# A change to a kernel

A Trainium2 kernel in raw Bass. Each change is traced through the code before it is run; then its result is given, and at the end why.

## The inputs

From the reference program:

~~~python
kernel_name = 'mk_seq_preln_d1_jaxref_r8_c5e590'
~~~

The reference program's inputs, by name, type and shape:

~~~text
L0_attn_x: float32 [8, 256, 256]
L0_attn_wq: float32 [256, 16, 128]
L0_attn_wk: float32 [256, 16, 128]
L0_attn_wv: float32 [256, 16, 128]
L0_attn_wo: float32 [16, 128, 256]
L0_ffn_gate_w: float32 [8, 256]
L0_ffn_w1: float32 [8, 256, 176]
L0_ffn_w3: float32 [8, 256, 176]
L0_ffn_w2: float32 [8, 176, 256]
L0_ffn_sw1: float32 [256, 352]
L0_ffn_sw3: float32 [256, 352]
L0_ffn_sw2: float32 [352, 256]
~~~

## The kernel

This version passes the check below. Parts that the changes do not touch are left out, as marked.

~~~python
from contextlib import ExitStack
import itertools
import numpy as np
import concourse.bass as bass
from concourse import mybir
F32 = mybir.dt.float32
F32R = mybir.dt.float32r
I32 = mybir.dt.int32
ALU = mybir.AluOpType
ACT = mybir.ActivationFunctionType
AX = mybir.AxisListType
P = 128
B, S, D = 8, 256, 256
N, H = 16, 128
# ... lines 15 to 19 left out
E, I = 8, 176
# ... lines 21 to 56 left out
def build(nc, x, wq, wk, wv, wo, gate_w, w1, w3, w2, sw1, sw3, sw2, cos_t, sin_t, mask_t, ident_t,
          order_t, base_t, own_t, route_t, plan_t, zero_t, out):
    ctx = ExitStack()
    with ctx:
# ... lines 61 to 135 left out
        before, behind = (route[:, a * E * E:(a + 1) * E * E].rearrange("p (i j) -> p i j", i=E) for a in range(2))
# ... lines 137 to 216 left out
        xnt_ps = sem("xnt_ps")
        xnt_hi = sem("xnt_hi")
        xnt_lo = sem("xnt_lo")
        resid_done = sem("resid_done")
        v_ps = sem("v_ps")
# ... lines 222 to 224 left out
        rope_mul = sem("rope_mul")
# ... lines 226 to 385 left out
        FIRST, LAST = 0, B - 1
# ... lines 387 to 405 left out
        def _(sp):
# ... lines 407 to 488 left out
            for g in range(G):
# ... lines 490 to 494 left out
                if g == G - 1:
                    sp.wait_ge(rope_mul, B * N)
# ... lines 497 to 538 left out
            out_t = out.rearrange("b (s p) d -> p (b s) d", p=P)
            for t in range(NT):
                if t < BY_POOL:
                    sp.wait_ge(fin_done, t + 1)
                else:
                    sp.wait_ge(ys_add, t + 1)
                sp.dma_start(out_t[:, t:t + 1, :], resid[:, t:t + 1, :]).then_inc(stored, 16)
            sp.wait_ge(stored, 16 * NT)
        @block.tensor
        def _(pe):
            def three(out, lhs, rhs, start, stop, more=False):
                for n, (a, b) in enumerate(((1, 0), (0, 0), (0, 1))):
                    mm = pe.matmul(out, lhs[a], rhs[b], start=start and n == 0, stop=stop and n == 2,
                                   skip_group_check=more)
                return mm
            def transpose_xn(b):
                pe.wait_ge(xn_done, b + 1)
                for c in range(DC):
                    for t in range(ST):
                        mm = pe.transpose(p_qk[0][:, c, t * P:(t + 1) * P],
                                          xn[:, t, c * P:(c + 1) * P], ident[:, :])
                mm.then_inc(xnt_ps, 1)
            def project(h, parts=(0, 1), first=False):
                for m in parts:
                    for c in range(DC):
                        if first and m == 0:
                            pe.wait_ge((first_lo, xnt_lo)[c], 1)
                            wait_pieces(pe, c + 1)
                        w = [wqk(m, b, h // GH, c, h % GH) for b in range(2)]
                        mm = three(p_qk[h % 2][:, m, :], w, [xnt[b][:, c] for b in range(2)],
                                   c == 0, c == DC - 1)
                if parts[-1] == 1:
                    mm.then_inc(qk_ps, 1)
            def values(unit, c, into=p_v):
                g, t = unit // 2, unit % 2
                mm = three(into[:, :], [xnt[b][:, c, t * P:(t + 1) * P] for b in range(2)],
                           [wvs(b, g)[:, c] for b in range(2)], c == 0, c == DC - 1)
                if c == DC - 1:
                    mm.then_inc(v_ps, 1)
            def scores(j):
                h, a = j % N, j % 2
                if j < WHOLE:
                    pe.wait_ge(rope_add, j + 1)
                else:
                    pe.wait_ge(qkt_lo, j + 1 - WHOLE)
                pe.matmul(p_s[a][:, 0, 0:P], roped[:, a, 0, 0:P], roped[:, a, 1, 0:P], start=True, stop=True)
                if j < WHOLE:
                    mm = pe.matmul(p_s[a][:, 1, :], roped[:, a, 0, P:2 * P], roped[:, a, 1, :], start=True, stop=True)
                else:
                    mm = three(p_s[a][:, 1, :], [qkt[a][b][:, 0, P:2 * P] for b in range(2)],
                               [qkt[a][b][:, 1, :] for b in range(2)], True, True)
                mm.then_inc(s_ps, 1)
            def transpose_probs(h):
                for k in range(3):
                    mm = pe.transpose(p_t[:, k, :], prob[h % 2][:, k * P:(k + 1) * P], ident[:, :])
                mm.then_inc(pt_ps, 1)
            def attend(h):
                g, cols = h // GH % 2, slice(h % GH * H, (h % GH + 1) * H)
                three(p_o[:, h % 2, :], [vbuf[g][b][:, cols] for b in range(2)],
                      [pts[b][:, :, :] for b in range(2)], True, False)
                pe.matmul(p_o[:, h % 2, P:2 * P], v_late[g][:, cols], pt_late[:, :], start=False,
                          stop=True).then_inc(o_ps, 1)
            def output(h):
                for t in range(ST):
                    mm = three(p_y[:, t, :], [att[h % 2][b][:, t * P:(t + 1) * P] for b in range(2)],
                               [wos(b)[:, h, :] for b in range(2)], h == 0 and t == 0,
                               h == N - 1 and t == ST - 1, more=True)
                mm.then_inc(y_ps, 1)
            def sequence(b):
                j0 = b * N
                soon = int(b is LAST)
                for h in range(12 if b is LAST else N):
                    pe.wait_ge(prob_done, j0 + h + 1)
                    transpose_probs(h)
                    if b is not LAST or h + 2 < N:
                        if b is not FIRST:
                            if h + soon == 6:
                                pe.wait_ge(xt2_cp, b)
                            if h + soon == 7:
                                pe.wait_ge(logit_done, b)
# ... lines 619 to 634 stand in the diff
                            return
                        if h % 4 == 0:
                            pe.wait_ge(v_hi, b * 8 + 2 + h // 2)
                        if h % 4 == 2:
                            pe.wait_ge(v_lo, b * 4 + 2 + h // 4)
                        if b is FIRST and h == 0:
                            pe.wait_ge(v_lo, 1)
                        if b is FIRST and h in (0, 1, 4, 5, 8, 9):
# ... lines 643 to 651 stand in the diff
                    pe.wait_ge(pt_lo, j0 + h + 1)
                    if h % GH == 0:
                        pe.wait_ge(v_lo, b * 4 + h // GH + 1)
                        pe.wait_ge(v_hi, b * 8 + 2 * (h // GH) + 2)
                    attend(h)
                    if b is not FIRST and h + soon == 10:
                        pe.wait_ge(max_done[1], j0 + h + 3)
                        ranks(b, soon)
                    if h >= 1 or b is not FIRST:
                        pe.wait_ge(o_lo, j0 + h)
                        if h == 1:
                            wait(pe, resid_done, b)
                        if b is FIRST and h % 2 == 1:
                            wait_pieces(pe, pieces_for("output", h - 1))
                        output((h - 1) % N)
                    if b is not FIRST and h + soon == 4:
                        pe.wait_ge(max_done[1], j0 + h + 3)
                        turn_rows(b, soon)
            def closing():
                j0 = LAST * N
                def probs(h):
                    pe.wait_ge(prob_done, j0 + h + 1)
                    transpose_probs(h)
                def attended(h):
                    pe.wait_ge(pt_lo, j0 + h + 1)
                    attend(h)
                def finished(h):
                    pe.wait_ge(o_lo, j0 + h + 1)
                    output(h)
                probs(12)
                scores(j0 + 14)
                up_s(0, 0)
                pe.wait_ge(v_lo, B * G)
                pe.wait_ge(v_hi, B * 2 * G)
                attended(12)
                finished(11)
                probs(13)
                up_s(0, 1)
                scores(j0 + 15)
                attended(13)
                finished(12)
                probs(14)
                up_s(1, 0)
                up_s(1, 1)
                attended(14)
                finished(13)
                probs(15)
                up_s(2, 0)
                finished(14)
                attended(15)
                up_s(2, 1)
                up_s(3, 0)
                finished(15)
            def turn_rows(n, a):
                pe.wait_ge(xn2_done, n)
                for t in range(ST):
                    for c in range(DC):
                        mm = pe.transpose(p_turn[a][:, t * DC + c, :], xn2[:, t, c * P:(c + 1) * P], ident[:, :])
                mm.then_inc(xt2_ps, 1)
            def gate_scores(n, a):
                pe.wait_ge(xt2_cp, n)
                for t in range(ST):
                    for c in range(DC):
                        mm = pe.matmul(p_gate[a][:, t, :], xt2[:, t * DC + c, :], gate_t[:, c, :], start=c == 0,
                                       stop=c == DC - 1)
                mm.then_inc(gate_ps, 1)
            def ranks(n, a):
                pe.wait_ge(routed, (n - 1) * RP + 5)
                pe.wait_ge(logit_done, n)
                pe.matmul(p_rank[a], order[:, 0, :], member[:, 0:ST * E], start=True, stop=False, skip_group_check=True)
                pe.matmul(p_rest[a], order[:, 1, :], member[:, :].rearrange("p (t e) -> p t e", e=E)[:, 0:3:2, :],
                          start=False, stop=True, skip_group_check=True).then_inc(rank_ps, 1)
            def up_s(t, u):
                if u == 0:
                    pe.wait_ge(xs_lo, t + 1)
                    if t == 0:
                        pe.wait_ge(rope_mul, B * N - 1)
                        pe.wait_ge(ups_in, 16)
                    elif t == 1:
                        pe.wait_ge(v_hi, B * 2 * G)
# ... lines 732 to 739 left out
                elif t == 0:
                    pe.wait_ge(rope_mul, B * N)
# ... lines 742 to 840 left out
            project(0, first=True)
            project(1)
# ... lines 843 to 847 left out
            for h in range(2):
                scores(h)
                pe.wait_ge(rope_mul, h + 1)
                wait_pieces(pe, 6)
                project(h + 2)
# ... lines 853 to 911 left out
        def _(dve):
# ... lines 913 to 939 left out
            def rope_sines(h):
# ... lines 941 to 945 left out
                op.then_inc(rope_mul, 1)
# ... lines 947 to 964 left out
            def xnt_low(b):
                dve.wait_ge(xnt_hi, b + 1)
                nc.vector.tensor_tensor(xnt[1][:, :, :], p_qk[0][:, :, :], xnt[0][:, :, :],
                                        ALU.subtract).then_inc(xnt_lo, 1)
# ... lines 969 to 1030 left out
            def closing():
# ... lines 1032 to 1045 left out
                dve.wait_ge(rope_mul, B * N)
# ... lines 1047 to 1230 left out
            for c, (ready, done) in enumerate(((first_hi, first_lo), (xnt_hi, xnt_lo))):
# ... lines 1232 to 1244 left out
            dve.wait_ge(rope_mul, 1)
# ... lines 1246 to 1287 left out
                    add_s(j + 2)
                if j >= 1:
                    low_e(j - 1)
                if j == TURN - 1:
                    rows_norm(B, LAST)
                if j == GATE + 1:
                    compare(B)
                if j == GATE + 3:
                    rows_rank(B)
                if j == RANK:
                    places(B, 2)
                if j == RANK + 1:
                    reduce_both(B)
                if j in range(RANK + 2, RANK + 9):
                    plan_tiles(1, j - RANK - 2)
                if j == NF:
                    dve.wait_ge(th_done, 1)
                    nc.vector.tensor_scalar(wtop[:, 0, :], th, 0.5, 0.5, ALU.mult, ALU.add)
                    nc.vector.tensor_scalar(wtop[:, 1, :], th, -0.5, 0.5, ALU.mult, ALU.add).then_inc(wtop_done, 1)
            low_e(NJ - 1)
            mult_s(S1)
            for t in range(S1 + 1, NT):
                if t + 1 < NT:
                    rows_low(t + 1)
                mult_s(t)
                low_s(t - 1)
                if t > S1 + 1:
                    add_s(t - 2)
                if t == BY_POOL:
                    dve.wait_ge(wtop_done, 1)
                if t >= BY_POOL:
                    finish_first(t)
                if BY_POOL <= t < NT - 1:
                    finish_second(t)
            low_s(NT - 1)
            finish_second(NT - 1)
            add_s(NT - 2)
            add_s(NT - 1)
        @block.scalar
        def _(act):
            def split_hi(n):
                _, seen = pieces[n]
                if n == NATT:
                    wait_pieces(act, NATT)
                if n >= NATT + 2:
                    act.wait_ge(kept[n % 2], kept_count(n - NATT - 2))
                act.wait_ge(staged[slot_of(n)], staged_count[n])
                for view, hi, lo in seen:
                    op = nc.scalar.copy(hi, view(stage[:, slot_of(n), :]))
                op.then_inc(w_hi, 1)
            def values_hi(unit, out=p_v):
                dst = (vbuf[unit // 2 % 2][0], v_late[unit // 2 % 2])[unit % 2]
                nc.scalar.copy(dst[:, :], out[:, :]).then_inc(v_hi, 1)
            def qkt_high(h):
                a = h % 2
                nc.scalar.copy(qkt[a][0][:, :, :], roped[:, a]).then_inc(qkt_hi, 1)
            def exps(j, h):
                a = h % 2
                for t, c in ((0, slice(0, P)), (1, slice(P, 3 * P))):
                    act.wait_ge(max_done[t], j + 1)
                    nc.scalar.activation(prob[a][:, c], prob[a][:, c], ACT.Exp, bias=bias[:, a, t:t + 1], scale=-1.0,
                                         accum_out=rsum[:, a, t:t + 1]).then_inc(exp_done[t], 1)
            def normalise(h):
                a = h % 2
                nc.scalar.activation(prob[a][:, 0:P], prob[a][:, 0:P], ACT.Copy, scale=rinv[:, a, 0:1])
                nc.scalar.activation(prob[a][:, P:3 * P], prob[a][:, P:3 * P], ACT.Copy,
                                     scale=rinv[:, a, 1:2]).then_inc(prob_done, 1)
            def xnt_high(b):
                act.wait_ge(xnt_ps, b + 1)
                nc.scalar.copy(xnt[0][:, :, :], p_qk[0][:, :, :]).then_inc(xnt_hi, 1)
            def sequence(b):
                j0 = b * N
                soon = int(b is LAST)
                for h in range(12 if b is LAST else N):
                    act.wait_ge(pt_ps, j0 + h + 1)
                    nc.scalar.copy(pt_late[:, :], p_t[:, 2, :])
                    nc.scalar.copy(pts[0][:, :, :], p_t[:, 0:2, :]).then_inc(pt_hi, 1)
                    if (b is not LAST or h + 3 < N) and j0 + h + 3 >= WHOLE:
                        act.wait_ge(rope_add, j0 + h + 4)
                        qkt_high((h + 3) % N)
# ... lines 1368 to 1377 stand in the diff
                        act.wait_ge(v_ps, b * 8 + 3 + h // 2)
                        values_hi((2 + h // 2) % 8)
                    act.wait_ge(o_ps, j0 + h + 1)
                    nc.scalar.copy(att[h % 2][0][:, :], p_o[:, h % 2, :]).then_inc(o_hi, 1)
                    if b is not FIRST:
                        if h + soon == 4:
                            rows_turned(b, soon)
                        if h + soon == 5:
                            logits(b, soon)
                    for n in split_now(b, h):
                        split_hi(n)
                    if b is FIRST and h == 9:
                        act.wait_ge(order_in, 16)
                        nc.scalar.copy(order[:, :, :], xt2[:, 0:2, :]).then_inc(order_set, 1)
            def closing():
                j0 = LAST * N
                def probs_high(h):
                    act.wait_ge(pt_ps, j0 + h + 1)
                    nc.scalar.copy(pt_late[:, :], p_t[:, 2, :])
                    nc.scalar.copy(pts[0][:, :, :], p_t[:, 0:2, :]).then_inc(pt_hi, 1)
                def scaled_by(h):
                    act.wait_ge(inv_done, j0 + h + 1)
                    normalise(h)
                def attended(h):
                    act.wait_ge(o_ps, j0 + h + 1)
                    nc.scalar.copy(att[h % 2][0][:, :], p_o[:, h % 2, :]).then_inc(o_hi, 1)
                probs_high(12)
                scaled_by(13)
                act.wait_ge(rope_add, j0 + 16)
                qkt_high(15)
                exps(j0 + 14, 14)
                attended(12)
                probs_high(13)
                rows_high(1)
                scaled_by(14)
                exps(j0 + 15, 15)
                attended(13)
                rows_high(2)
                probs_high(14)
                scaled_by(15)
                attended(14)
                rows_high(3)
                probs_high(15)
                silu_s(0)
                attended(15)
                silu_s(1)
            def rows_turned(n, a):
                act.wait_ge(xt2_ps, n)
                nc.scalar.copy(xt2[:, :, :], p_turn[a][:, :, :]).then_inc(xt2_cp, 1)
            def logits(n, a):
                act.wait_ge(gate_ps, n)
                nc.scalar.copy(pair[:, 1, :], p_gate[a].rearrange("p t e -> p (t e)")).then_inc(logit_done, 1)
            def rows_high(t):
                act.wait_ge(xs_in[t % XSLOTS], 16 * (t // XSLOTS + 1))
                if t == 0:
                    act.wait_ge(qk_ps, B * N)
                    act.wait_ge(v_ps, B * 2 * G)
                if t >= 2:
                    act.wait_ge(us_ps, 2 * t - 2)
                nc.scalar.copy(xs_t[0][:, t % 2], xs_slot[t % XSLOTS]).then_inc(xs_hi, 1)
            def silu_s(t):
                act.wait_ge(us_ps, 2 * t + 1)
                if t in (2, 3):
                    act.wait_ge(as_ps, t - 1)
                nc.scalar.activation(acts_s[:, t % 2, :], p_us(t, 0)[:, 0:UW], ACT.Silu).then_inc(sil_s_done, 1)
            def high_s(t):
                act.wait_ge(as_ps, t + 1)
                if t == 1:
                    act.wait_ge(o_ps, B * N)
                for lo, hi, r in ((0, SB - 1, P), (SB - 1, SB, S_TAIL)):
                    op = nc.scalar.copy(act_s[t % 2][0][0:r, lo:hi, :], p_as[t % 2][0:r, lo:hi, :])
                op.then_inc(as_hi, 1)
            def high_x(j):
                act.wait_ge(xe_ps, j + 1)
                nc.scalar.copy(xe_t[0][:, j % 2], p_xe[:, 0:DC, :]).then_inc(xe_hi, 1)
            def silu_e(j):
                act.wait_ge(ue_ps, j + 1)
                nc.scalar.activation(acts_e[:, j % 2, 0:I], p_ue[j % 2][:, 0:I], ACT.Silu).then_inc(sil_e_done, 1)
            def high_e(j):
                act.wait_ge(ae_ps, j + 1)
# ... lines 1458 to 1543 left out
        def _(pool):
# ... lines 1545 to 1553 left out
            def sequence(b):
                j0 = b * N
                soon = int(b is LAST)
                for h in range(13 if b is LAST else N):
                    if b is not LAST or h + 3 < N - 1:
                        pool.wait_ge(rope_mul, j0 + h + 4)
# ... lines 1560 to 1679 left out
            pool.wait_ge(rope_mul, 2)
# ... lines 1681 to 1683 left out
            pool.wait_ge(rope_mul, 3)
# ... lines 1685 to 1767 left out
~~~

## The check

Each version is built for the chip and then run in the instruction-level simulator with its race detector on. The run must end, and the outputs must be finite and agree with the reference within bounds. A version can fail by a data race, a semaphore race, a deadlock, NaN or inf, wrong values, a read of memory that it has not written, or a refusal by the build. The simulator fills memory that was never written with NaN and refuses most reads of bytes that still belong to an earlier tile.

## Change 1, to the kernel above

~~~diff
--- before.py
+++ after.py
@@ -619,16 +619,22 @@
                             if h + soon == 12:
                                 pe.wait_ge(place_done, 2 * b)
                     if b is not LAST or h + 4 < N:
-                        if h == 12:
-                            pe.wait_ge(xnt_lo, b + 2)
                         if b is FIRST and h in (0, 2, 4, 6, 8, 10):
                             wait_pieces(pe, pieces_for("heads", h))
-                        pe.wait_ge(rope_mul, j0 + h + 3)
-                        project((h + 4) % N, (0,))
+                        if h != 12:
+                            pe.wait_ge(rope_mul, j0 + h + 3)
+                            project((h + 4) % N, (0,))
                     if b is not LAST or h + 2 < N:
                         scores(j0 + h + 2)
                     if b is not LAST or h + 4 < N:
-                        project((h + 4) % N, (1,))
+                        if h == 12:
+                            pe.wait_ge(xnt_lo, b + 2)
+                            project(0)
+                        else:
+                            project((h + 4) % N, (1,))
+                    if h == 11 and b is not LAST:
+                        pe.wait_ge(rope_mul, j0 + 15)
+                        transpose_xn(b + 1)
                     unit = (2 + h // 2) % (2 * G)
                     def half_values():
                         if b is LAST and unit < 2:
@@ -643,9 +649,6 @@
                             wait_pieces(pe, pieces_for("values", h))
                         values(unit, h % 2)
                     half_values()
-                    if h == 11 and b is not LAST:
-                        pe.wait_ge(rope_mul, j0 + 15)
-                        transpose_xn(b + 1)
                     if b is not FIRST and h + soon == 5:
                         pe.wait_ge(max_done[1], j0 + h + 3)
                         gate_scores(b, soon)
@@ -1368,10 +1371,10 @@
                     if b is not LAST or h + 1 < N:
                         act.wait_ge(inv_done, j0 + h + 2)
                         normalise((h + 1) % N)
+                    if h == 11 and b is not LAST:
+                        xnt_high(b + 1)
                     if b is not LAST or h + 2 < N:
                         exps(j0 + h + 2, (h + 2) % N)
-                    if h == 11 and b is not LAST:
-                        xnt_high(b + 1)
                     if b is LAST and h == 11:
                         rows_high(0)
                     if h % 2 == 1 and (b is not LAST or h < 12):
~~~

### Trace

1. The hunks in order.
 - PE, before scores: at h == 12 the waits `xnt_lo >= b + 2` and `rope_mul >= j0 + h + 3` and the part 0 projection are skipped. This touches p_qk[0].
 - PE, after scores: at h == 12 it waits for xnt_lo, then runs `project(0)` with both parts.
 - PE: `rope_mul >= j0 + 15` and `transpose_xn(b + 1)` at h == 11 move from after `half_values()` to before it. This touches p_qk[0], xn, xnt_ps, and by order xnt and the values PSUM.
 - ACT: `xnt_high(b + 1)` at h == 11 moves before `exps`. This touches xnt[0], xnt_hi and prob.

2. Does project(0) at h = 12 lose a wait? The removed wait is rope_mul >= j0 + 15. PE already passed `pe.wait_ge(rope_mul, j0 + 15)` at h = 11 of the same b, and the counter rises by one per head. Head 14 is the last user of p_qk[0] before the transpose, and count j0 + 15 covers it. Covered.

3. Are p_qk[0] and xnt ready for project(0)? `xnt_low` reads p_qk[0] and xnt[0] and increments xnt_lo. For sequence b + 1 the count is b + 2, which is the value PE awaits. xnt_low itself waits for xnt_hi >= b + 2, so ACT's copy is finished too. With parts (0, 1) the call increments qk_ps once, as the split calls did. Scores for head 14 now precede it and use roped and qkt, not p_qk[0]. This step closes on xnt_lo.

4. Does the transpose hit p_qk[0] while head 14 is read, or disturb head 15? At h = 11, project(15) writes p_qk[15 % 2] = p_qk[1], both parts before the transpose. Head 14 was projected at h = 10, and its multiplication is covered by rope_mul j0 + 15. The transpose's own target is free.

5. What does values at h = 11 read? For b = 0, h = 11, unit = (2 + 5) % 8 = 7 and the call is values(7, 1). Its operands are `xnt[b][:, c, t * P:(t + 1) * P]`, with c = 1 and t = 1: columns 128 to 255 of xnt[0][:, 1] and xnt[1][:, 1], holding sequence 0. The early return is for b LAST and unit < 2, so it does not apply. ACT's wait at h = 11, v_ps >= b * 8 + 3 + 5 = 8, confirms that this is the eighth unit of sequence 0. Units 0 and 1 of the next sequence begin at h = 12.

6. Who overwrites those bytes? `xnt_high(1)` waits xnt_ps >= 2 and runs `nc.scalar.copy(xnt[0][:, :, :], p_qk[0][:, :, :])`, all of xnt[0]. Before the change, transpose_xn(1) followed values(7, 1) on PE. The Trainium skill's TensorE page says matmuls start and complete in program order, so xnt_ps then implied that the reads were over. Now xnt_ps is incremented by the last transpose, ahead of values(7, 1). Reaching 2 says nothing about those three matmuls.

7. Does another wait on ACT order them? In ACT's h = 11 trip, the waits before xnt_high are pt_ps >= 12, rope_add >= 15, inv_done >= 13 and xnt_ps >= 2. pt_ps 12 comes from transpose_probs(11), earlier than values on PE. inv_done 13 concerns head 12, whose scores PE issued at h = 10. The wait on v_ps >= 8, which values(7, 1) would satisfy, comes after xnt_high and exps, and o_ps >= 12 later still. The DVE lines behind inv_done are left out. However, a DVE wait for v_hi of unit 7 there could not be met, because values_hi(7) follows on ACT. No printed edge orders the read before the write.

8. Middle and last trips: for b = 3 the same pair appears with xnt_ps 5 and v_ps 32. For b = 7 the guard `b is not LAST` excludes both, so the fault occurs at b = 0 to 6. DVE's xnt_low, which waits only on xnt_hi as printed, similarly overwrites xnt[1], the second operand.

9. Could moving xnt_high before exps lock the engines? ACT now waits for PE's transpose, which needs rope_mul 15, before it runs exps for head 13. Head 14's projection was issued at h = 10. Whether DVE puts its rope work behind exp_done of head 13 stands in lines left out. The printed lines show no cycle: ACT needs no v_ps before xnt_high, and DVE can do head 13's maximum independently.

10. Operand shapes and engines are unchanged and no storage is added. The certain defect is the unordered overwrite of xnt[0], and of xnt[1] after it, against values(7, 1) at h = 11 of sequence 0. The race detector should report it before any comparison of values, so a data race is the forecast; a cycle through unseen DVE order is a weaker possibility.

Verdict before the run: it fails with a data race (chance of passing: 4 in 100).

### Result

The version failed with a data race.

~~~text
RaceCondition: Single-core race (core 0)
WRITE(xnt_hi) without proper synchronization with prior op READ(xnt_hi) which is PE instruction #449, but this WRITE is only synchronized with PE instructions through #446.
Prior Instruction I-1436 :  PE Matmult out=[dt.float32@bank2_set:[[512, 128], [1, 512]]] in=[dt.float32r@w_lo_set+11776:[[16384, 128], [1, 512]], dt.float32r@xnt_hi_set+384:[[512, 128], [1, 128]]] start_tensor_calc=False stop_tensor_calc=True tile_size=(128, 128) tile_position=(0, 0)  update:S[v_ps]++1
Current Instruction I-12314 : ACT TensorCopy wait:S[xnt_ps]>=2 out=[dt.float32r@xnt_hi_set:[[512, 128], [1, 512]]] in=[dt.float32@bank0_set:[[512, 128], [1, 512]]]  update:S[xnt_hi]++1
~~~

## Trying a fix

Steps 5 and 6 found it: PE #449, reading xnt_hi_set+384, is the last matmul of values(7, 1); ACT I-12314 waits only xnt_ps >= 2, reaching #446. ACT must also await v_ps >= b * 8 + 8, which keeps both moves and orders step 8's xnt_low.

~~~diff
--- before.py
+++ after.py
@@ -1373,4 +1373,5 @@
                         normalise((h + 1) % N)
                     if h == 11 and b is not LAST:
+                        act.wait_ge(v_ps, b * 8 + 8)
                         xnt_high(b + 1)
                     if b is not LAST or h + 2 < N:
~~~

Matmul #449 itself raises v_ps to 8, so the copy follows its reads, and xnt_low follows through xnt_hi. PE reaches that increment without needing ACT's later exps or values_hi. The next v_ps increment comes after PE's h == 12 wait on v_hi, which ACT raises after this wait. The remaining risk is a DVE order in left-out lines that dislikes xnt_high before exps; ACT already awaited rope_add for head 14 there, so a cycle seems unlikely. Chance of passing: 86 in 100.

The patched version passed the check.

The run confirms that the added `v_ps` wait orders the overwrite; the patched version was not run on a chip. The patch cures the fault and keeps both moves, but ACT's copy can no longer overlap `values(7, 1)`, and `exps` queues behind that wait. "must also await" is too strong: any edge after those reads would serve. The forecast's "already awaited rope_add for head 14" omits the guard `j0 + h + 3 >= WHOLE`; it is a guess, as WHOLE is not printed.

## Why change 1 failed

The rule comes from the message and the code: an overwrite by another engine needs a wait on an increment that follows the old reads. Before the change `xnt_ps` served, because `transpose_xn(b + 1)` stood after `half_values()`, and the TensorE page says that matmuls complete in program order.

On a chip (not run) no semaphore orders ACT's copy against the weight reads, and the architecture page calls unsynchronised concurrent access a real hazard. Wrong values are possible; whether timing would hide it is not shown.

The trace in hindsight. The forecast was right, and step 6 decided it. Step 7 lists "rope_add >= 15" among ACT's waits without its guard `j0 + h + 3 >= WHOLE`. The number is right (0 + 11 + 4), but WHOLE is not printed, so whether that wait exists at b = 0 rests on a left-out line; either way it does not cover the reads. Step 7's DVE argument and step 9 also lean on left-out DVE lines. The patched version keeps `xnt_high` before `exps` and the early transpose, which settles step 9's doubt about a cycle in the simulator. Step 8's second overwrite, `xnt_low` over xnt[1], is ordered in the patched version through `xnt_hi`, which ACT raises only after its `v_ps` wait. Step 10 calls that overwrite certain too, but the message reports only xnt[0], and the waits that DVE passes before `xnt_low` are in part left out, so for xnt[1] the defect is likely rather than shown.

To carry over. When a producer whose semaphore releases an overwrite is moved earlier on its engine, list the instructions it moved past, and check whether they use the buffer that the released engine will overwrite and whether another wait still orders them before it.
